# A change to a kernel

A Trainium2 kernel in raw Bass. Each change is traced through the code before it is run; then its result is given, and at the end why.

## The inputs

The reference program's inputs, by name, type and shape:

~~~text
L0_attn_hidden_states: float32 [2, 2048, 256]
L0_attn_Wq: float32 [256, 256]
L0_attn_bq: float32 [256]
L0_attn_Wqa: float32 [256, 16]
L0_attn_bqa: float32 [16]
L0_attn_Wk: float32 [256, 256]
L0_attn_bk: float32 [256]
L0_attn_Wka: float32 [256, 16]
L0_attn_bka: float32 [16]
L0_attn_Wt: float32 [256, 256]
L0_attn_bt: float32 [256]
L0_ffn_norm_weight: float32 [256]
L0_ffn_router_w: float32 [8, 256]
L0_ffn_sw1: float32 [256, 1024]
L0_ffn_sb1: float32 [1024]
L0_ffn_sw2: float32 [1024, 256]
L0_ffn_sb2: float32 [256]
L0_ffn_ew1: float32 [8, 256, 1024]
L0_ffn_eb1: float32 [8, 1024]
L0_ffn_ew2: float32 [8, 1024, 256]
L0_ffn_eb2: float32 [8, 256]
~~~

## The kernel

This version passes the check below. Parts that the changes do not touch are left out, as marked.

~~~python
from contextlib import ExitStack
import numpy as np
import concourse.bass as bass
from concourse import mybir
ALU = mybir.AluOpType
ACT = mybir.ActivationFunctionType
F32 = mybir.dt.float32
F32R = mybir.dt.float32r
BF16 = mybir.dt.bfloat16
I32 = mybir.dt.int32
U32 = mybir.dt.uint32
X = mybir.AxisListType.X
# ... lines 13 to 19 left out
NT = T // P
# ... lines 21 to 23 left out
ZGRP = [(0, 8), (8, 16), (16, 24), (24, 32)]
# ... lines 25 to 65 left out
def build(nc, x, consts, attn, norm, bt, wpack, b1pack, b2pack, out):
    with ExitStack() as ctx:
# ... lines 68 to 231 left out
        proj_ps, x1_ready = sem("proj_ps"), sem("x1_ready")
# ... lines 233 to 235 left out
        z_even, z_odd, zT_ps, zT_ready = sem("z_even"), sem("z_odd"), sem("zT_ps"), sem("zT_ready")
# ... lines 237 to 267 left out
        def _(sp):
# ... lines 269 to 302 left out
            for c in range(NC):
                sp.wait_ge(z_even, 2 * (c + 1))
                sp.wait_ge(z_odd, 2 * (c + 1))
# ... lines 306 to 348 left out
        def _(pool):
# ... lines 350 to 354 left out
            for i, (a, z) in enumerate(ZGRP):
# ... lines 356 to 385 left out
        def _(pe):
# ... lines 387 to 484 left out
            def project(q):
                before = [p for p in range(q) if proj_bank[p] == proj_bank[q]]
                if before:
                    pe.wait_ge(x1_ready, before[-1] + 1)
# ... lines 489 to 511 left out
            def turn_z(q):
                pe.wait_ge(z_even, q + 1)
                pe.wait_ge(z_odd, q + 1)
# ... lines 515 to 572 left out
            def up(g, slot, groups=None):
                pe.wait_ge(xhi_ready, g + 1)
                rows, per = nrow[g] * P, 4 // nrow[g]
                for j in groups or range(2 * nrow[g]):
                    n = G0[g] + j
                    if n >= 4:
                        pe.wait_ge(hid_ready, n - 3)
                    for i in range(per):
                        acc = psU[:, n % 4, i * rows:(i + 1) * rows]
                        cols = [slice(k * H + (j * per + i) * P, k * H + (j * per + i + 1) * P) for k in range(KD)]
                        for k in range(KD):
                            mm(acc, whi[slot][:, cols[k]], xhl[:, k, 0, 0:rows], start=(k == 0), stop=False)
                        for k in range(KD):
                            mm(acc, wlo[slot][:, cols[k]], xhl[:, k, 0, 0:rows], start=False, stop=False)
                        if j == 0 and i == 0:
                            pe.wait_ge(xlo_ready, g + 1)
                        for k in range(KD):
                            last = mm(acc, whi[slot][:, cols[k]], xhl[:, k, 1, 0:rows], start=False, stop=(k == KD - 1))
                    last.then_inc(up_ps, 1)
# ... lines 592 to 649 left out
            turn_rows(10)
            turn_probs(0, 0)
            turn_rows(11)
            pool_rows(0, 0)
            busy(psU[:, 3, 0:256], 1)
            turn_pooled(0, 0)
            project_pooled(0, 0)
            turn_rows(12)
            turn_rows(13)
            fold_key(0)
            turn_rows(14)
            score(0, 1)
            turn_rows(15)
            turn_max(0, 1)
            busy(psU[:, 3, 0:256], 1)
            spread_max(0, 1)
            score(1, 0)
            turn_probs(0, 1)
            turn_max(1, 0)
            pool_rows(0, 1)
            spread_max(1, 0)
            pe.wait_ge(xnT_ready, NT // 2)
            busy(psT[:, 0, 0:256], 1)
            turn_pooled(0, 1)
            turn_probs(1, 0)
            project_pooled(0, 1)
            pool_rows(1, 0)
            mix(0)
            turn_pooled(1, 0)
            project(0)
            project_pooled(1, 0)
            project(1)
            fold_key(1)
            project(2)
            score(1, 1)
            project(3)
            turn_max(1, 1)
            project(4)
            spread_max(1, 1)
            project(5)
            turn_probs(1, 1)
            project(6)
            pool_rows(1, 1)
            turn_z(0)
            turn_z(1)
            turn_pooled(1, 1)
            project_pooled(1, 1)
            project(7)
            mix(1)
            turn_z(2)
            project(8)
            turn_z(3)
            project(9)
            turn_z(4)
            project(10)
            turn_z(5)
            project(11)
            turn_z(6)
            project(12)
            turn_z(7)
            project(13)
            project(14)
            project(15)
            router(0)
            turn_z(8)
            turn_z(9)
            pe.wait_ge(w_lo[0], 1)
            pe.wait_ge(x1_ready, NT // 2 - 3)
            up(0, 0, (0,))
            turn_z(10)
# ... lines 720 to 732 stand in the diff
                pe.wait_ge(logits_sb, r + 1)
                for i in range(4):
                    last = nc.tensor.transpose(psT[:, r, i * P:(i + 1) * P], lgT[:, r, i * P:(i + 1) * P], ident)
                last.then_inc(lgT_ps, 1)
            for g in range(NG):
# ... lines 738 to 744 stand in the diff
                    find(0)
                if g == FIND + 1:
                    find(5)
                pe.wait_ge(w_lo[1], u + 1)
                down(g, (2 * u + 1) % 4)
        @block.scalar
        def _(act):
            copy = ACT.Copy
            def rows_out(q):
                act.wait_ge(xnT_ps, q + 1)
                nc.scalar.activation(xT[:, q // 2, :, q % 2 * 256:(q % 2 + 1) * 256],
                                     psT[:, q % 2, :].rearrange("p (k n) -> p k n", k=KD),
                                     copy).then_inc(xnT_ready, 1)
            def normalise_odd(i):
                act.wait_ge(nmr_ready, i + 1)
                for t in [t for t in by_act if GRP[i][0] <= t < GRP[i][1]]:
                    nc.scalar.activation(z_sb[:, t, :], x_sb[:, t, :], ACT.Identity, bias=nmr[:, t:t + 1],
                                         scale=rstd[:, t:t + 1]).then_inc(xn_odd, 1)
            def z_rows(a, z):
                act.wait_ge(nmr2_ready, a // 8 + 1)
                for t in range(a, z):
                    nc.scalar.activation(z_sb[:, t, :], x_sb[:, t, :], ACT.Identity, bias=nmr[:, t:t + 1],
                                         scale=zscale[:, t:t + 1]).then_inc(z_odd if t % 2 else z_even, 1)
            def split_hi(h, u, slot):
                act.wait_ge(raw_loaded[h], 16 * (u + 1))
                for half in (slice(0, W2 // 2), slice(W2 // 2, W2)):
                    nc.scalar.activation(whi[slot][:, half], raw[:, h, half], copy).then_inc(w_hi[h], 1)
            def exponentials(b, r):
                act.wait_ge(bias_ready[b], r + 1)
                nc.scalar.activation(prob[:, b, :], psU[:, b, :], ACT.Exp, bias=small[:, b, 4:5], scale=SCALE,
                                     accum_out=small[:, b, 5:6]).then_inc(prob_ready[b], 1)
            def probs_out(b, r):
                act.wait_ge(probT_ps[b], r + 1)
                nc.scalar.activation(eT[:, b].rearrange("p i g h -> p (i g h)"), psU[:, 2 + b, :],
                                     copy).then_inc(probT_ready[b], 1)
            def pooled_out(b, r):
                act.wait_ge(rsum_ready[b], r + 1)
                nc.scalar.activation(pooled[:, b, :], psD[:, b, C_POOL:C_POOL + D], copy,
                                     scale=small[:, b, 6:7]).then_inc(pooled_div[b], 1)
            def mix_out(b):
                act.wait_ge(m_ps[b], 1)
                nc.scalar.activation(mhl[:, 0].rearrange("p k n -> p (k n)"), psU[:, b, :], copy).then_inc(m_ready[b], 1)
            def rows_high(n):
                act.wait_ge(xnT_ready, 2 * (n + 1))
                nc.scalar.activation(xhigh[n // 4][:, n % 4].rearrange("p k n -> p (k n)"),
                                     xT[:, n].rearrange("p k n -> p (k n)"), copy).then_inc(xhigh_ready, 1)
            def z_out(q):
                act.wait_ge(zT_ps, q + 1)
                for k in range(KD):
                    last = nc.scalar.activation(xT[:, q // 2, k, q % 2 * 256:(q % 2 + 1) * 256], psT[:, q % 2, k * 256:(k + 1) * 256],
                                                copy, scale=nw[:, k:k + 1])
                last.then_inc(zT_ready, 1)
            def logits_out(r):
                act.wait_ge(logits_ps, r + 1)
                nc.scalar.activation(lgT[:, r, :], psD[:, r, :], copy).then_inc(logits_sb, 1)
            def turned_hi(g):
                rows = nrow[g] * P
                if kinds[g] == "S":
                    if g:
                        act.wait_ge(up_ps, G0[g])
                    else:
                        act.wait_ge(z_stored[0], 32)
                    for k in range(KD):
                        last = nc.scalar.activation(xhl[:, k, 0, :], xT[:, nth[g], k, :], copy)
                else:
                    act.wait_ge(blkT_ps, g - SA + 1)
                    for k in range(KD):
                        last = nc.scalar.activation(xhl[:, k, 0, 0:rows], psT[:, k, 0:rows], copy, scale=nw[:, k:k + 1])
                last.then_inc(xhi_ready, 1)
            def rows_outs(first, end):
                for q in range(first, end):
                    rows_out(q)
            def z_outs(first, end):
                for q in range(first, end):
                    z_out(q)
            normalise_odd(0)
            rows_outs(0, 4)
            normalise_odd(1)
            rows_outs(4, 8)
            normalise_odd(2)
            rows_out(8)
            exponentials(0, 0)
            rows_out(9)
            probs_out(0, 0)
            rows_outs(10, 12)
            pooled_out(0, 0)
            normalise_odd(3)
            rows_outs(12, 14)
            rows_high(0)
            rows_high(1)
            rows_outs(14, 16)
            exponentials(0, 1)
            probs_out(0, 1)
            rows_high(2)
            rows_high(3)
            pooled_out(0, 1)
            exponentials(1, 0)
            probs_out(1, 0)
            pooled_out(1, 0)
            mix_out(0)
            for n in range(4, 8):
                rows_high(n)
            split_hi(0, 0, 0)
            exponentials(1, 1)
            probs_out(1, 1)
            z_rows(0, 8)
            act.wait_ge(nw_loaded, 16)
            z_out(0)
            pooled_out(1, 1)
            z_out(1)
            mix_out(1)
            z_outs(2, 4)
# ... lines 857 to 866 stand in the diff
                n = G0[g] + j
                act.wait_ge(up_ps, n + 1)
                if n >= 4:
                    act.wait_ge(hlo_ready, lows_before[n - 4] + 1)
                if kinds[g] == "C" and j < 2:
                    nc.scalar.activation(hid[:, n % 4, :], psU[:, n % 4, :], copy).then_inc(hid_ready, 1)
                    return
                for i in range(per):
                    m = (j - 2 if kinds[g] == "C" else j) * per + i
                    acc = psU[:, n % 4, i * rows:(i + 1) * rows]
                    last = nc.scalar.activation(hid[:, n % 4, i * rows:(i + 1) * rows], acc, ACT.Relu,
                                                bias=b1[:, u % 2, m:m + 1])
                    if rows == 512 and not high_by_dve[L0[g] + j]:
                        last = nc.scalar.activation(hhi[:, j * 512:(j + 1) * 512], acc, ACT.Relu,
                                                    bias=b1[:, u % 2, m:m + 1])
                last.then_inc(hid_ready, 1)
            def hidden(g):
# ... lines 884 to 900 stand in the diff
                nc.scalar.activation(value_hot[i % 2][:, :, 0, :], unit_hot[i % 2][:], copy,
                                     scale=cst[:, C_ROW:C_ROW + 1]).then_inc(value_hot_ready, 1)
            for r in range(2):
                act.wait_ge(lgT_ps, r + 1)
                nc.scalar.activation(
                    pr[:, r * 16:(r + 1) * 16, :].rearrange("p (g i) e -> p i g e", g=4),
                    psT[:, r, :].rearrange("p (i g e) -> p i g e", i=4, g=4)[:, :, :, 0:E],
                    ACT.Exp, scale=-1.0).then_inc(el_ready, 1)
            act.wait_ge(z_stored[3], 32)
            for j in range(4, 8):
                evict(0, j)
            for g in range(NG):
                if g:
                    hidden(g)
                if g == FIND:
                    row_values(2)
                if g + 1 < NG:
                    turned_hi(g + 1)
                if g == FIND:
                    row_values(3)
                    row_values(4)
                    row_values(5)
                if g == FIND - 1:
                    row_values(0)
                    row_values(1)
                if g == FIND + 1:
                    row_values(6)
                    row_values(7)
                    act.wait_ge(found_ps, NP // PAIRS)
                if g == 0:
                    act.wait_ge(rank_ps, 1)
                    nc.scalar.activation(posm[:], psT[:, 1, 0:NT * E].rearrange("p (t e) -> p e t", e=E), copy)
                    nc.scalar.activation(tot[:], psT[:, 1, NT * E:2 * NT * E].rearrange("p (t e) -> p e t", e=E),
                                         copy).then_inc(rank_read, 1)
                if g + 1 < NG and use[g + 1] > use[g]:
                    u = use[g + 1]
                    if g == SA - 1:
                        split_hi(0, u, 2 * u % 4)
                        act.wait_ge(xlo_ready, RING)
                    else:
                        act.wait_ge(down_done, Q0[g])
                    split_hi(1, u, (2 * u + 1) % 4)
                    if u + 1 <= SLOTS + 1 and not late_w1[g + 1]:
                        act.wait_ge(up_ps, G0[g + 1])
                        split_hi(0, u + 1, 2 * (u + 1) % 4)
        @block.vector
        def _(dve):
            count = [0]
            def link(ins):
                count[0] += 1
                ins.then_inc(dve_step, 1)
                dve.wait_ge(dve_step, count[0])
            V = nc.vector
            def moments(a, z, rms, ready):
                st = stats[:, a:z, :]
                V.tensor_tensor(ssum[:, a:z], st[:, :, 1], st[:, :, 4], ALU.add)
                V.tensor_tensor(sm2[:, a:z], st[:, :, 2], st[:, :, 5], ALU.add)
                link(V.tensor_tensor(sdif[:, a:z], st[:, :, 1], st[:, :, 4], ALU.subtract))
                V.tensor_scalar(mean[:, a:z], ssum[:, a:z], 0.5, None, ALU.mult)
                V.tensor_scalar(sm2[:, a:z], sm2[:, a:z], 1.0 / D, 0.0 if rms else EPS_LN, ALU.mult, ALU.add)
                link(V.scalar_tensor_tensor(sdif[:, a:z], sdif[:, a:z], 0.25, sdif[:, a:z], ALU.mult, ALU.mult))
                if not rms:
                    V.tensor_tensor(vare[:, a:z], sdif[:, a:z], sm2[:, a:z], ALU.add).then_inc(ready, 1)
                    return
                link(V.tensor_tensor(var[:, a:z], sdif[:, a:z], sm2[:, a:z], ALU.add))
                link(V.tensor_scalar(vare[:, a:z], var[:, a:z], EPS_LN, None, ALU.add))
                V.scalar_tensor_tensor(vare[:, a:z], vare[:, a:z], EPS_RMS, var[:, a:z],
                                       ALU.mult, ALU.add).then_inc(ready, 1)
            def stats_of(c):
                if c >= 2:
# ... lines 971 to 1017 left out
                V.tensor_scalar(small[:, b, 4:5], small[:, b, 3:4], SCALE, None, ALU.mult).then_inc(bias_ready[b], 1)
            def first_lo(h, n):
                half = slice(n * W2 // 2, (n + 1) * W2 // 2)
                dve.wait_ge(w_hi[h], n + 1)
                last = V.tensor_tensor(wlo[h][:, half], raw[:, h, half], whi[h][:, half].bitcast(F32), ALU.subtract)
                if n:
                    last.then_inc(w_lo[h], 1)
            def reciprocal_sum(b, r):
                dve.wait_ge(pooled_ps[b], r + 1)
                V.reciprocal(small[:, b, 6:7], psD[:, b, C_SUM:C_SUM + 1]).then_inc(rsum_ready[b], 1)
            def add_groups(b, r):
                dve.wait_ge(pooledT_ps[b], r + 1)
                V.tensor_reduce(pool_sb[:, b], psD[:, b, C_POOL:C_POOL + D]
                                .rearrange("p (k g h) -> p k h g", k=KD, g=4)[:, :, 0:NH, :], X,
                                ALU.add).then_inc(pooled_sb[b], 1)
            def own_head(b, r):
                dve.wait_ge(headed_ps[b], r + 1)
                link(V.tensor_tensor(dtmp[:, b], psD[:, b, C_HEAD:C_HEAD + KD * P].rearrange("p (n h) -> p n h", n=KD)[:, :, 0:NH],
                                     hm, ALU.mult))
                link(V.tensor_reduce(dred[:, b, :], dtmp[:, b], X, ALU.add))
            def pooled_query(b):
                own_head(b, 0)
                link(V.tensor_tensor(pq[:, b, :], dred[:, b, :], att[:, A_BQ:A_BQ + KD], ALU.add))
                for n in range(KD):
                    last = V.tensor_scalar(gk[:, n, b, :], wka[:, n, :], pq[:, b, n:n + 1], None, ALU.mult)
                last.then_inc(gk_ready[b], 1)
            def folded_key(b):
                dve.wait_ge(key_ps[b], 1)
                V.tensor_copy(bk_[:, b], psD[:, b, C_FOLD:C_FOLD + KD * P].rearrange("p (k h) -> p k h", k=KD)[:, :, 0:32])
                V.tensor_tensor(small[:, b, 0:1], psD[:, b, C_SB:C_SB + 1], att[:, A_BKA:A_BKA + 1],
                                ALU.add).then_inc(key_ready[b], 1)
            def pooled_key(b):
                dve.wait_ge(att_loaded, 16)
                own_head(b, 1)
                link(V.tensor_tensor(dred[:, b, :], dred[:, b, :], att[:, A_BK:A_BK + KD], ALU.add))
                link(V.tensor_tensor(pk[:, b, :], dred[:, b, :], pq[:, b, :], ALU.mult))
                for n in range(KD):
                    last = V.scalar_tensor_tensor(gt[:, b, n, :], wt[:, n, :], pk[:, b, n:n + 1], eye[:, n, :],
                                                  ALU.mult, ALU.add)
                last.then_inc(mix_ready[b], 1)
            def bias_row(b):
                dve.wait_ge(crow_ps[b], 1)
                link(V.tensor_tensor(crow, psD[0:2, b, 0:D], bt_bc[0:2, :], ALU.add))
                link(V.tensor_copy(chi.bitcast(F32R), crow))
                V.scalar_tensor_tensor(cpair[0:2, b, :], chi, cst[0:2, C_HILO:C_HILO + 1], crow,
                                       ALU.mult, ALU.add).then_inc(crow_ready[b], 1)
            def mix_low(b):
                dve.wait_ge(m_ready[b], 1)
                V.tensor_tensor(mhl[:, 1].rearrange("p k n -> p (k n)"), psU[:, b, :],
                                mhl[:, 0].rearrange("p k n -> p (k n)").bitcast(F32), ALU.subtract).then_inc(m_low[b], 1)
            def rows_low(n):
                dve.wait_ge(score_ps[n // 4], 2)
                dve.wait_ge(xhigh_ready, n + 1)
                V.tensor_tensor(xlow[:, n].rearrange("p k n -> p (k n)"), xT[:, n].rearrange("p k n -> p (k n)"),
                                xhigh[n // 4][:, n % 4].rearrange("p k n -> p (k n)").bitcast(F32),
                                ALU.subtract).then_inc(xlow_ready, 1)
            def add_rows(q):
                dve.wait_ge(proj_ps, q + 1)
                pair = x_sb[:, 2 * q:2 * q + 2, :]
                V.tensor_tensor(pair, psU[:, 2 * ((q + 1) % 2) if q < NT // 4 else q % 4, :]
                                .rearrange("p (t n) -> p t n", t=2), pair, ALU.add).then_inc(x1_ready, 1)
                dve.wait_ge(x1_ready, q + 1)
                V.bn_stats(stats[:, 2 * q, :], x_sb[:, 2 * q, :])
                link(V.bn_stats(stats[:, 2 * q + 1, :], x_sb[:, 2 * q + 1, :]))
            def second_moments_of(i):
                a, z = ZGRP[i]
                moments(a, z, True, var2_ready)
            def z_offsets(i):
                dve.wait_ge(zscale_ready, i + 1)
                a, z = ZGRP[i]
                V.scalar_tensor_tensor(nmr[:, a:z], mean[:, a:z], -1.0, zscale[:, a:z],
# ... lines 1089 to 1094 stand in the diff
                                    ALU.subtract, ALU.mult).then_inc(z_odd if t % 2 else z_even, 1)
            def turned_lo(g):
                dve.wait_ge(xhi_ready, g + 1)
                rows = nrow[g] * P
                for k in range(KD):
                    if kinds[g] == "S":
                        last = V.tensor_tensor(xhl[:, k, 1, :], xT[:, nth[g], k, :], xhl[:, k, 0, :].bitcast(F32), ALU.subtract)
                    else:
                        last = V.scalar_tensor_tensor(xhl[:, k, 1, 0:rows], psT[:, k, 0:rows], nw[:, k:k + 1],
                                                      xhl[:, k, 0, 0:rows].bitcast(F32), ALU.mult, ALU.subtract)
                last.then_inc(xlo_ready, 1)
            V.memset(flat[:, 0:256], 1.0).then_inc(fill_ready, 1)
            dve.wait_ge(fill_ready, 1)
            for b in range(B):
                V.tensor_scalar(cpair[:, b, :], flat[:, 0:D], 0.0, None, ALU.mult)
            stats_of(0)
            first_moments(0)
            stats_of(2)
            offsets(0)
            normalise_even(0, 8)
            first_moments(1)
            stats_of(4)
            offsets(1)
            normalise_even(8, 16)
            folded_query()
            first_moments(2)
            helpers()
            row_max(0, 0)
            offsets(2)
            normalise_even(16, 20)
            head_max(0, 0)
            normalise_even(20, 24)
            softmax_bias(0, 0)
            stats_of(6)
            first_moments(3)
            reciprocal_sum(0, 0)
            offsets(3)
            normalise_even(24, 28)
            add_groups(0, 0)
            normalise_even(28, 32)
            dve.wait_ge(table_loaded, 16)
            pooled_query(0)
            folded_key(0)
            row_max(0, 1)
            head_max(0, 1)
            softmax_bias(0, 1)
            rows_low(0)
            row_max(1, 0)
            head_max(1, 0)
            rows_low(1)
            reciprocal_sum(0, 1)
            softmax_bias(1, 0)
            add_groups(0, 1)
            rows_low(2)
            pooled_key(0)
            reciprocal_sum(1, 0)
            rows_low(3)
            mix_low(0)
            dve.wait_ge(bt_loaded, 16)
            bias_row(0)
            add_groups(1, 0)
            add_rows(0)
            pooled_query(1)
            add_rows(1)
            folded_key(1)
            add_rows(2)
            row_max(1, 1)
            add_rows(3)
            head_max(1, 1)
            second_moments_of(0)
            softmax_bias(1, 1)
            add_rows(4)
            z_offsets(0)
            rows_low(4)
            add_rows(5)
            add_rows(6)
            reciprocal_sum(1, 1)
            V.tensor_copy(rwT.rearrange("p k n -> p (k n)"), rw_in).then_inc(rw_ready, 1)
            rows_low(5)
            add_groups(1, 1)
            rows_low(6)
            pooled_key(1)
            rows_low(7)
            add_rows(7)
            second_moments_of(1)
            mix_low(1)
            bias_row(1)
            z_offsets(1)
            add_rows(8)
            first_lo(0, 0)
            add_rows(9)
            first_lo(0, 1)
# ... lines 1187 to 1200 stand in the diff
                part = slice(j * 512, (j + 1) * 512)
                dve.wait_ge(hid_ready, n + 1)
                if high_by_dve[L0[g] + j]:
                    V.tensor_copy(hhi[:, part], hid[:, n % 4, :]).then_inc(hhi_ready, 1)
                    dve.wait_ge(hhi_ready, casts[L0[g] + j])
                    if kinds[g] == "C":
                        dve.wait_ge(down_done, Q0[g])
                V.tensor_tensor(hlo[:, part], hid[:, n % 4, :], hhi[:, part].bitcast(F32),
                                ALU.subtract).then_inc(hlo_ready, 1)
            def lows(g, first, end):
                for j in range(first, end):
                    low(g, j)
            def hidden(g):
                if late_w1[g]:
                    low(g, 0)
                    whole_half(use[g] + 1, 0)
                    lows(g, 1, 3)
                    whole_half(use[g] + 1, 1)
                    lows(g, 3, 8)
                else:
                    lows(g, 0, 2 * nrow[g])
            def whole_half(u, n):
                half = slice(n * W2 // 2, (n + 1) * W2 // 2)
                slot = 2 * u % 4
                dve.wait_ge(raw_loaded[0], 16 * (u + 1))
                V.tensor_copy(whi[slot][:, half], raw[:, 0, half]).then_inc(w_hi[0], 1)
                half_lo(0, u, n)
            def out_rows_of(g, q):
                n, u = Q0[g] + q, use[g]
                acc = psD[:, n % 2, :].rearrange("p (s n) -> p s n", s=2)
                if kinds[g] == "S":
                    row = x_sb[:, 4 * nth[g] + q, :]
                    if g > SA:
                        dve.wait_ge(bias_added, NT)
                    dve.wait_ge(down_done, n + 1)
                    V.tensor_tensor(row, acc[:, 0, :], row, ALU.add).then_inc(half_added, 1)
                else:
                    y = n - Q0[SA]
                    row = yo[:, y % 4, :]
                    dve.wait_ge(b2_loaded[u % 2], 16 * (u // 2 + 1))
                    dve.wait_ge(down_done, n + 1)
                    if y >= 4:
                        dve.wait_ge(y_stored[y % 4], 16 * (y // 4))
                    V.tensor_tensor(row, acc[:, 0, :], b2[:, u % 2, :], ALU.add).then_inc(half_added, 1)
                dve.wait_ge(half_added, n + 1)
                V.tensor_tensor(row, acc[:, 1, :], row, ALU.add).then_inc(out_done, 1)
            def half_lo(h, u, n):
                half = slice(n * W2 // 2, (n + 1) * W2 // 2)
                slot = (2 * u + h) % 4
                dve.wait_ge(w_hi[h], 2 * u + n + 1)
                last = V.tensor_tensor(wlo[slot][:, half], raw[:, h, half], whi[slot][:, half].bitcast(F32), ALU.subtract)
                if n:
                    last.then_inc(w_lo[h], 1)
            def finish(g):
                u = use[g] + 1
                fresh = g + 1 < NG and use[g + 1] == u
                ahead = fresh and u + 1 <= SLOTS + 1 and not late_w1[g + 1]
                if g + 1 < NG:
                    turned_lo(g + 1)
                if nrow[g] == 4:
                    if g == SA - 1:
                        half_lo(0, u, 0)
                        half_lo(0, u, 1)
                    out_rows_of(g, 0)
                    if fresh:
                        half_lo(1, u, 0)
                    out_rows_of(g, 1)
                    if fresh:
                        half_lo(1, u, 1)
                    out_rows_of(g, 2)
                    if ahead:
                        half_lo(0, u + 1, 0)
                        half_lo(0, u + 1, 1)
                    if kinds[g + 1] != "C":
                        out_rows_of(g, 3)
                    if kinds[g] == "A" and kinds[g + 1] != "C":
                        shared_bias(nth[g])
                else:
                    if kinds[g] == "C":
                        out_rows_of(g - 1, 3)
                    half_lo(1, u, 0)
                    half_lo(1, u, 1)
                    for q in range(nrow[g]):
                        out_rows_of(g, q)
                    if kinds[g] == "C":
                        shared_bias(nth[g - 1])
                    if ahead:
                        half_lo(0, u + 1, 0)
                        half_lo(0, u + 1, 1)
            def shared_bias(i):
                if i == 0:
                    dve.wait_ge(bias_loaded, 16)
                    dve.wait_ge(out_done, 4 * SA)
                for t in range(3 * i, min(NT, 3 * i + 3)):
                    V.tensor_tensor(x_sb[:, t, :], x_sb[:, t, :], b2s[:], ALU.add).then_inc(bias_added, 1)
            def over_e(ap):
                return ap.rearrange("p (t o) -> p t o", o=1).to_broadcast([P, NT, E])
            def line(tensor):
                return tensor[:].rearrange("p t e -> p (t e)")
            def best(src, row, onehot):
                link(V.tensor_reduce(top[:, row, :], src[:], X, ALU.max))
                link(V.tensor_tensor(ra[:], src[:], over_e(top[:, row, :]), ALU.is_equal))
                link(V.scalar_tensor_tensor(line(ra), line(ra), -float(E), iota.rearrange("p t e -> p (t e)"),
                                            ALU.mult, ALU.add))
# ... lines 1305 to 1312 stand in the diff
            best(pr, 0, oh1)
            lows(0, 4, 8)
            out_rows_of(0, 0)
            link(V.scalar_tensor_tensor(line(pr2), line(oh1), -2.0, line(pr), ALU.mult, ALU.add))
            best(pr2, 2, oh2)
            V.tensor_copy(tri_hot[:].rearrange("p s n -> p (s n)"), cst[:, C_TRI:C_TRI + 2 * P])
            V.tensor_tensor(ones_hot[:], line(oh1), line(oh2), ALU.add).then_inc(onehot_ready, 1)
            out_rows_of(0, 1)
            link(V.tensor_tensor(top[:, 4, :], top[:, 0, :], top[:, 2, :], ALU.add))
            link(V.tensor_scalar(top[:, 4, :], top[:, 4, :], EPS_W, None, ALU.add))
            link(V.reciprocal(top[:, 5, :], top[:, 4, :]))
            V.tensor_tensor(top[:, 6, :], top[:, 0, :], top[:, 5, :], ALU.mult)
            link(V.tensor_tensor(top[:, 7, :], top[:, 2, :], top[:, 5, :], ALU.mult))
            turned_lo(1)
            def per_e(ap, n):
                return ap.rearrange("p (e o) -> p e o", o=1).to_broadcast([P, E, n])
            def counts():
                dve.wait_ge(rank_read, 1)
                link(V.tensor_tensor_scan(inc[:].rearrange("p e t -> p (e t)"), cst[:, C_SCAN:C_SCAN + E * NT],
                                          tot[:].rearrange("p e t -> p (e t)"), 0.0, ALU.mult, ALU.add))
                link(V.tensor_tensor(tot[:], inc[:], tot[:], ALU.subtract))
                V.tensor_tensor(posm[:], posm[:], tot[:], ALU.add)
                link(V.tensor_tensor(thr[:], inc[:, :, NT - 1:NT].to_broadcast([P, E, MAXU]),
                                     cst[:, C_THR:C_THR + E * MAXU].rearrange("p (e m) -> p e m", e=E), ALU.is_gt))
                V.tensor_reduce(cnt[:, 0, :], thr.rearrange("p e (m r) -> p e m r", r=4)[:, :, :, 3], X, ALU.add)
                V.tensor_reduce(half_u[:], thr.rearrange("p e (m r) -> p e m r", r=2)[:, :, :, 1], X, ALU.add)
                link(V.tensor_reduce(whole_u[:], thr, X, ALU.add))
                V.scalar_tensor_tensor(cnt[:, 1, :], cnt[:, 0, :], -2.0, half_u[:], ALU.mult, ALU.add)
                link(V.scalar_tensor_tensor(cnt[:, 2, :], half_u[:], -2.0, whole_u[:], ALU.mult, ALU.add))
                link(V.tensor_tensor_scan(cum[:].rearrange("p c e -> p (c e)"), cst[:, C_CUM:C_CUM + 3 * E],
                                          cnt[:].rearrange("p c e -> p (c e)"), 0.0, ALU.mult, ALU.add))
            def places():
                link(V.tensor_scalar(ends[:, 0, :], cum[:, 0, :], 4.0 * P, None, ALU.mult))
                link(V.tensor_scalar(base[:, 0:1], ends[:, 0, E - 1:E], float(ROW_B), None, ALU.max))
                link(V.tensor_scalar(ends[:, 1, :], cum[:, 1, :], 2.0 * P, base[:, 0:1], ALU.mult, ALU.add))
                link(V.tensor_scalar(base[:, 1:2], ends[:, 1, E - 1:E], float(ROW_C), None, ALU.max))
                link(V.tensor_scalar(ends[:, 2, :], cum[:, 2, :], float(P), base[:, 1:2], ALU.mult, ALU.add))
                V.tensor_scalar(base[:, 2:3], ends[:, 1, E - 1:E], float(ROW_C - 2 * P), float(ROW_B - 2 * P - ROW_C),
                                ALU.is_gt, ALU.mult)
                V.scalar_tensor_tensor(offs[:, 0, :], cnt[:, 0, :], -4.0 * P, ends[:, 0, :], ALU.mult, ALU.add)
                V.scalar_tensor_tensor(offs[:, 1, :], cnt[:, 1, :], -2.0 * P, ends[:, 1, :], ALU.mult, ALU.add)
                link(V.scalar_tensor_tensor(offs[:, 2, :], cnt[:, 2, :], -float(P), ends[:, 2, :], ALU.mult, ALU.add))
                V.tensor_scalar(over[:], offs[:, 2, :], float(ROW_END), None, ALU.is_ge)
                link(V.tensor_scalar(base[:, 3:4], base[:, 2:3], float(ROW_C - 2 * P - ROW_END), None, ALU.add))
                link(V.scalar_tensor_tensor(offs[:, 2, :], over[:], base[:, 3:4], offs[:, 2, :], ALU.mult, ALU.add))
                link(V.tensor_scalar(edge[:, 0, :], cnt[:, 0, :], 4.0 * P, None, ALU.mult))
                link(V.scalar_tensor_tensor(edge[:, 1, :], cnt[:, 1, :], 2.0 * P, edge[:, 0, :], ALU.mult, ALU.add))
                V.tensor_tensor(lift[:, 0, :], offs[:, 1, :], edge[:, 0, :], ALU.subtract)
                link(V.tensor_tensor(lift[:, 1, :], offs[:, 2, :], edge[:, 1, :], ALU.subtract))
                link(V.tensor_tensor(lift[:, 1, :], lift[:, 1, :], lift[:, 0, :], ALU.subtract))
                link(V.tensor_tensor(lift[:, 0, :], lift[:, 0, :], offs[:, 0, :], ALU.subtract))
            def whole_positions():
                V.tensor_tensor(tot[:], posm[:], per_e(edge[:, 0, :], NT), ALU.is_ge)
                link(V.tensor_tensor(inc[:], posm[:], per_e(edge[:, 1, :], NT), ALU.is_ge))
                V.tensor_tensor(tot[:], tot[:], per_e(lift[:, 0, :], NT), ALU.mult)
                V.tensor_tensor(inc[:], inc[:], per_e(lift[:, 1, :], NT), ALU.mult)
                link(V.tensor_tensor(posm[:], posm[:], per_e(offs[:, 0, :], NT), ALU.add))
                link(V.tensor_tensor(tot[:], tot[:], inc[:], ALU.add))
                link(V.tensor_tensor(posm[:], posm[:], tot[:], ALU.add))
            def own_positions():
                for k, (onehot, prod) in enumerate(((oh1, ra), (oh2, pr2))):
                    link(V.tensor_tensor(prod[:], onehot[:], posm[:].rearrange("p e t -> p t e"), ALU.mult))
                    link(V.tensor_reduce(top[:, 4 + k, :], prod[:], X, ALU.add))
                    V.tensor_copy(pos[:, k, :], top[:, 4 + k, :])
            def experts_of_slots():
                rho = cst[:, C_RHO:C_RHO + SLOTS * E].rearrange("p (n e) -> p n e", e=E)
                first = 0
                for row, skip in ((0, 0), (1, NA), (2, NA + NBT)):
                    n = SLOTS - skip
                    last = V.tensor_tensor(bcmp[:, first:first + n, :], rho[:, skip:, :],
                                           ends[:, row:row + 1, :].to_broadcast([P, n, E]), ALU.is_ge)
# ... lines 1384 to 1428 left out
            low(1, 0)
            places()
            lows(1, 1, 4)
            experts_of_slots()
            lows(1, 4, 8)
# ... lines 1434 to 1438 left out
            turned_lo(2)
# ... lines 1440 to 1444 left out
            for q in range(4):
                hot(2 + q)
                out_rows_of(2, q)
                if q == 0:
                    turned_lo(3)
            lows(3, 0, 4)
            hot(6)
            lows(3, 4, 8)
# ... lines 1453 to 1455 left out
            turned_lo(4)
# ... lines 1457 to 1475 left out
            for g in range(SA + SLOTS, NG):
                for first, last in ((0, 2), (2, 4), (4, 6), (6, 8)):
                    lows(g, first, last)
# ... lines 1479 to 1481 left out
                if g + 1 < NG:
                    turned_lo(g + 1)
# ... lines 1484 to 1547 left out
~~~

## The check

Each version is built for the chip and then run in the instruction-level simulator with its race detector on. The run must end, and the outputs must be finite and agree with the reference within bounds. A version can fail by a data race, a semaphore race, a deadlock, NaN or inf, wrong values, a read of memory that it has not written, or a refusal by the build. The simulator fills memory that was never written with NaN and refuses most reads of bytes that still belong to an earlier tile. The race detector takes semaphore waits and drains, with what follows from them, as order. Queue order serves between TensorE's matmuls and transposes, except in the row-tile case below; on another engine it does not order a compute instruction's write after an earlier compute instruction's read, whatever the distance. It also counts as data races, when nothing orders them, two engines on one PSUM bank and 32-partition quadrant, reads included; two matmuls from different row tiles of one tiling mode into one bank and quadrant; and two Pool instructions in which different Q7 cores both read or both write the same 16 partitions, the cores being counted from each operand's start partition. A wait on an engine's compute instruction covers its earlier compute instructions. Most reads of SBUF or PSUM bytes last written under another tensor's name are refused, padding included.

## Change 1, to the kernel above

~~~diff
--- before.py
+++ after.py
@@ -720,13 +720,15 @@
             turn_z(11)
             pe.wait_ge(x1_ready, NT // 2 - 2)
             up(0, 0, (1,))
+            pe.wait_ge(x1_ready, NT // 2 - 1)
+            up(0, 0, (2,))
             turn_z(12)
             turn_z(13)
             pe.wait_ge(x1_ready, NT // 2)
-            up(0, 0, (2,))
+            up(0, 0, (3,))
             turn_z(14)
             turn_z(15)
-            up(0, 0, (3,))
+            up(0, 0, (4,))
             router(1)
             pe.wait_ge(zT_ready, NT // 2)
             for r in range(2):
@@ -738,7 +740,7 @@
                 u = use[g]
                 if kinds[g] != "C":
                     pe.wait_ge(w_lo[0], u + 1)
-                    up(g, 2 * u % 4, range(4, 8) if g == 0 else None)
+                    up(g, 2 * u % 4, range(5, 8) if g == 0 else None)
                 if 0 <= g + 1 - SA < SLOTS:
                     turn(g + 1 - SA)
                 if g == FIND:
@@ -857,10 +859,9 @@
             z_rows(8, 16)
             z_outs(4, 6)
             split_hi(1, 0, 1)
-            z_rows(16, 20)
             z_outs(6, 8)
-            z_rows(20, 24)
             turned_hi(0)
+            z_rows(16, 24)
             z_outs(8, 10)
             def evict(g, j):
                 u, rows, per = use[g], nrow[g] * P, 4 // nrow[g]
@@ -884,17 +885,18 @@
                 act.wait_ge(b1_loaded[use[g] % 2], 16 * (use[g] // 2 + 1))
                 for j in range(steps[g]):
                     evict(g, j)
+            z_outs(10, 12)
+            logits_out(0)
             act.wait_ge(b1_loaded[0], 16)
             act.wait_ge(z_stored[1], 32)
             act.wait_ge(z_stored[2], 32)
-            z_outs(10, 12)
             evict(0, 0)
-            z_outs(12, 14)
             evict(0, 1)
+            z_out(12)
+            evict(0, 2)
+            z_out(13)
+            evict(0, 3)
             z_outs(14, 16)
-            evict(0, 2)
-            logits_out(0)
-            evict(0, 3)
             logits_out(1)
             def row_values(i):
                 act.wait_ge(unit_hot_ready, i + 1)
@@ -1089,6 +1091,8 @@
                                        ALU.mult, ALU.mult).then_inc(nmr2_ready, 1)
             def last_z_rows():
                 i = len(ZGRP) - 1
+                dve.wait_ge(z_even, ZGRP[i][0] // 2)
+                dve.wait_ge(z_odd, ZGRP[i][0] // 2)
                 dve.wait_ge(zscale_ready, i + 1)
                 for t in range(*ZGRP[i]):
                     V.tensor_scalar(z_sb[:, t, :], x_sb[:, t, :], mean[:, t:t + 1], zscale[:, t:t + 1],
@@ -1187,14 +1191,13 @@
             add_rows(10)
             add_rows(11)
             second_moments_of(2)
-            first_lo(1, 0)
             add_rows(12)
+            add_rows(13)
             z_offsets(2)
-            add_rows(13)
+            turned_lo(0)
             add_rows(14)
             add_rows(15)
             second_moments_of(3)
-            turned_lo(0)
             last_z_rows()
             def low(g, j):
                 n = G0[g] + (j + 2 if kinds[g] == "C" else j)
@@ -1305,8 +1308,11 @@
                 link(V.tensor_reduce(top[:, row + 1, :], ra[:], X, ALU.min))
                 link(V.tensor_scalar(top[:, row + 1, :], top[:, row + 1, :], float(E), None, ALU.add))
                 link(V.tensor_tensor(onehot[:], iota, over_e(top[:, row + 1, :]), ALU.is_equal))
-            lows(0, 0, 4)
+            low(0, 0)
+            first_lo(1, 0)
+            lows(0, 1, 3)
             first_lo(1, 1)
+            low(0, 3)
             dve.wait_ge(el_ready, 2)
             link(V.tensor_scalar(line(pr), line(pr), 1.0, None, ALU.add))
             link(V.reciprocal(line(pr), line(pr)))
~~~

### Trace

1. The diff, hunk by hunk.
 - PE prologue: up group 2 moves ahead of `turn_z(12)` with a wait of `x1_ready` 15. Group 3 takes the place of 2 and group 4 the place of 3. Touches psU banks 2, 3, 0, `up_ps`, `hid_ready`.
 - PE main loop: g = 0 keeps `range(5, 8)`.
 - ACT: `z_rows(16, 24)` moves behind `turned_hi(0)`. Touches `z_sb`, `xhl`, `z_even`, `z_odd`, `xhi_ready`.
 - ACT: evictions 0..3 are interleaved with `z_out` 12..15, and `logits_out(0)` goes in front.
 - DVE `last_z_rows`: two new waits for 12.
 - DVE: `turned_lo(0)` moves up, `z_offsets(2)` moves behind `add_rows(13)`, and `first_lo(1, 0)` leaves.
 - DVE: `first_lo(1, 0)` and `(1, 1)` go between the lows.

2. PSUM banks of the earlier `up` groups. For q >= 8, `add_rows` reads `q % 4` of psU, so projects 12, 13, 14, 15 sit in banks 0, 1, 2, 3. `up` writes `n % 4`, with G0[0] = 0 (n = j, from `G0[g] + j`, first group). Group 2 writes bank 2, last read by `add_rows(14)`, which raises `x1_ready` to 15; the new wait is NT // 2 - 1 = 15 (z groups run to 32, so NT = 32). Group 3 writes bank 3, last read by `add_rows(15)`, behind the wait for 16. Each wait names exactly the reader of its bank.

3. Group 4 is n = 4, bank 0. `pe.wait_ge(hid_ready, n - 3)` asks for 1. That increment hangs on the last activation of `evict(0, 0)`, after both possible reads of the bank (hid and hhi). So bank 0 is free. Groups 5..7 ask for 2, 3, 4. `up_ps` still rises in the order 0..7, so `evict` waits of n + 1 mean the same groups. `(4,)` and `range(5, 8)` are truthy, so `groups or ...` takes them; together all eight run once.

4. Can PE at group 4 lock with ACT? ACT runs z_out 10, 11, logits 0, evict 0, evict 1, z_out 12, evict 2, z_out 13, evict 3, z_out 14, 15, logits 1. PE runs turn 10, 11, up 1, up 2, turn 12, 13, up 3, turn 14, 15, up 4, router 1. Evict 1 needs up 1, which follows turn 11; two psT banks need only older z_outs. Evict 2 needs up 2, before turn 12 on PE. Evict 3 needs up 3, after turn 13, which at strictest reuses the bank of z_out 11. Turn 14 needs z_out 12 and turn 15 needs z_out 13; neither depends on a later PE item. Group 4 needs evict 0, long before. `logits_out(1)` follows everything ACT owes PE. No cycle; the guard inside `turn_z` is left out, but bank `q % 2` bounds it.

5. `logits_out(0)` ahead of `evict(0, 0)`: it waits `logits_ps` 1 from `router(0)`, which PE issues before `turn_z(8)`. `z_outs(10, 12)` already needs later PE work, so the wait is met. It reads psD bank 0; the psD use by `down` comes after `logits_sb` waits on PE.

6. Could `turned_hi(0)` lock or race, now without `z_rows(16, 24)` before it? It follows `z_outs(6, 8)`. `turn_z(7)` is after `project(12)`, whose bank 0 asks for `x1_ready` 9; `add_rows(8)` precedes every moved DVE line. Rows 8..15 come from `z_rows(8, 16)`, waiting `nmr2_ready` 2, set by `z_offsets(1)`. `z_stored[0]` needs only rows 0..7. It reads xT block 0, written by z_outs 0 and 1. Those and the `xhi_ready` write are on ACT; the read of xT 0 after z_out 1 has the same ACT predecessor as before, with many activations between, but on ACT a later place in the queue does not show that the earlier activation has completed. The `z_stored[0]` wait does not name z_out 1; however `turn_z(3)` and later reuse the psT bank only after `zT_ready`, and ACT waits for `zT_ps` 8 in z_out 7, which carries the completion of z_out 1 back, given the bank guard.

7. xT blocks written earlier: z_out 6 and 7 overwrite xT block 3. Its DVE reader `rows_low(3)` precedes `z_offsets(1)`, whose `nmr2_ready` ACT waited for. The overwrite is ordered.

8. DVE at `turned_lo(0)`: it waits `xhi_ready` 1. Ahead of it are add_rows 12 and 13, needing project 13, whose bank 1 asks `x1_ready` 10. Nothing ACT does before `turned_hi(0)` waits on a DVE item behind `turned_lo(0)`. PE `up(0, 0, (0,))` waits `xlo_ready` 1 and `x1_ready` 13, both reached. `add_rows(14)` and `(15)` need projects 14 and 15, issued on PE before that `up`. No lock. Whether `xhl` shares bytes with a project operand is decided in left-out lines; the high half was already written after only project 12 in the printed order.

9. `z_offsets(2)` behind `add_rows(13)`: it reads `mean[:, 16:24]`, written in `second_moments_of(2)` and followed there by `link`. It waits `zscale_ready` 3. `z_rows(16, 24)` waits 16 // 8 + 1 = 3, the same count that 20 // 8 + 1 gave. x_sb rows 16..23 are complete at add_rows 11.

10. Semaphore race on `z_even`: ACT adds 12 (rows 0..23) and DVE adds 4. DVE could formerly not start until `turned_lo(0)` had waited for ACT past `z_rows(20, 24)`; that order is gone. The new lines `dve.wait_ge(z_even, ZGRP[i][0] // 2)` and its odd twin ask for 24 // 2 = 12 each, all of ACT's increments. So PE and SP waits up to 12 can only be met by ACT. ACT reaches `z_rows(16, 24)` with no need of `last_z_rows`, so no lock either. Removing the block took an order away and these two lines replace it.

11. Could the earlier evictions overwrite z rows still being read? `z_stored[1]` and `[2]` are waited before evict 0 and `z_stored[3]` before evict 4, which suggests hid and hhi may lie over `z_sb`. Transposes of rows 0..23 are q 0..11; `z_outs(10, 12)` still precedes evict 0, so `zT_ps` 12 is held. Rows 26..31 may still be read by turns 13, 14 and 15 during evict 2 and 3. But in the printed old code evict 2 and 3 also ran ahead of the wait for `z_stored[3]`, whose store reads those rows, so their targets cannot overlap rows 24..31 in a version that passed the race detector. Evict 4 comes after `z_outs(14, 16)`. The allocation itself is left out.

12. `first_lo(1, 0)` after `low(0, 0)`: it waits `w_hi[1]` 1 from `split_hi(1, 0, 1)`, early on ACT. `w_lo[1]` still rises once, at `(1, 1)`; PE waits for it only before `down`. `first_lo(1, 1)` now needs evict 2 rather than evict 3, so it is not later in the dependence graph. `low` order stays 0, 1, 2, 3, so `hlo_ready` counts and `casts` keep their meaning, and `evict(0, 4)` still gets its first low.

13. New operands: none; all instructions existed, and only waits and order changed. Weighing: no printed line gives a cycle, a bank conflict or a mixed semaphore. The riskiest new access is group 4 writing psU bank 0 in the prologue, closed by `pe.wait_ge(hid_ready, n - 3)`; the next is the shared `z_even`, closed by the two DVE waits. Remaining doubt lies in unseen aliasing of `xhl`, hhi and hlo. The forecast is a pass.

Verdict before the run: it passes the check (chance of passing: 82 in 100).

### Result

The version passed the check. It also gave the right result on a Trainium2 chip.

## Why change 1 passed

A near version failed with a semaphore race:

~~~text
SemaphoreRace: DVE (I-8581) increments semaphore 218:z_even from 12 to 13 and is not ordered after PE (I-2380)'s wait for it >= 9, which can be met by Activation (I-6861) (incremented it to 9) and also by this update: on hardware the wait may pass after either.
~~~

From that version to this one:

~~~diff
--- before.py
+++ after.py
@@ -1092,4 +1092,6 @@
             def last_z_rows():
                 i = len(ZGRP) - 1
+                dve.wait_ge(z_even, ZGRP[i][0] // 2)
+                dve.wait_ge(z_odd, ZGRP[i][0] // 2)
                 dve.wait_ge(zscale_ready, i + 1)
                 for t in range(*ZGRP[i]):
~~~

The place most easily broken is the pair `z_even`/`z_odd`, raised by two engines: ACT adds 12 to each (rows 0 to 23), DVE adds 4 in `last_z_rows` (rows 24 to 31).

Before the change, `turned_lo(0)` stood directly before `last_z_rows` and waited for `xhi_ready`, which ACT raised in `turned_hi(0)` only after `z_rows(20, 24)`. That kept DVE behind ACT's twelfth increment. Now `turned_hi(0)` precedes `z_rows(16, 24)`, so the wait no longer covers rows 16 to 23, and `zscale_ready` does not name ACT's rows.

`dve.wait_ge(z_even, ZGRP[i][0] // 2)` and its odd twin restore the order: 24 // 2 = 12, ACT's whole share.

The near version lacks these two lines. Its message names DVE's step from 12 to 13 against PE's wait for 9, which is `turn_z(8)` with `q + 1`. With only 8 from ACT, a DVE row could supply the ninth and let PE read row 16 before it is written; that harm was not run on the chip. The message names `z_even` only; `z_odd` has the same shape.

The rule, from the message: a wait must not be one that can be met by one engine's increment and also by an unordered increment of another engine.

The trace in hindsight. Step 10 decided it: it found the order lost with the moved `z_rows` block and the two waits that replace it, the near version's fault.

Step 1 is false in "keeps `range(5, 8)`": the change turns `range(4, 8)` into `range(5, 8)`, as group 4 moved to the prologue. Step 3 counts the groups correctly.

Step 13 ranked psU bank 0 first and the shared semaphore second; the near run failed on the second.

Steps 4 and 6 lean on the left-out guard in `turn_z`, step 6 on the left-out stores, steps 8 and 11 on left-out allocations. The pass settles for the simulator that none of these gave a deadlock or a reported race; the chip run shows a right result there, not every ordering.

To carry over. When a block of increments moves past a signal on one engine, and another engine also raises that semaphore, check whether the signal was what kept the second engine's increments behind the first's, and whether a wait for the first engine's full count, or another order behind those increments or behind the waits that they meet, replaces it.
